# A change to a kernel

A Trainium2 kernel in raw Bass. Each change is traced through the code before it is run; then its result is given, and at the end why.

## The inputs

From the reference program:

~~~python
kernel_name = 'mk_gnn_preln_d2_gnn_r8_a77a34'
~~~

The reference program's inputs, by name, type and shape:

~~~text
x: float32 [12500, 64]
src: int32 [412500]
dst: int32 [412500]
edge_attr_16: float32 [412500, 16]
L0_gnn_W: float32 [64, 64]
L0_gnn_b: float32 [64]
L1_gnn_W_l: float32 [64, 64]
L1_gnn_b_l: float32 [64]
L1_gnn_W_r: float32 [64, 64]
L1_gnn_b_r: float32 [64]
L1_gnn_W_e: float32 [16, 64]
L1_gnn_att: float32 [4, 16]
L1_gnn_bias: float32 [64]
L1_gnn_gamma: float32 [64]
L1_gnn_beta: float32 [64]
~~~

## The kernel

This version passes the check below. Parts that the changes do not touch are left out, as marked.

~~~python
import concourse.bass as bass
from concourse import mybir
from contextlib import ExitStack
F32 = mybir.dt.float32
BF16 = mybir.dt.bfloat16
I32 = mybir.dt.int32
I16 = mybir.dt.int16
ALU = mybir.AluOpType
ACT = mybir.ActivationFunctionType
AX = mybir.AxisListType
ENG = mybir.EngineType
N = 12500
E = 412500
C = 64
H = 4
HC = C // H
ED = 16
T = 128
GT = 8
SLOTS = 4
GE = GT * T
BODIES = -(-E // (SLOTS * GE))
GROUPS = BODIES * SLOTS
BLK = -(-(GROUPS * GT) // T)
TILES = BLK * T
NP, NJ = 125, 100
JC = 4
CHUNKS = NJ // JC
NW = N + T
CD = C + H
BIG = 1.0e38
SLOPE = 0.2
LN_EPS = 1e-5
BN_EPS = 1e-5
DEN_EPS = 1e-16
PARTS = 5
JP = NJ // PARTS
JE = 10
ENDS = NJ // JE
REAL = -(-E // T)
SLOTS0 = 3
FG = 2 * SLOTS0
K = 29
DW = 6
PIECES = [range(k, min(k + 8, K)) for k in range(0, K, 8)]
HI = -(-N // T)
FAST = -(-REAL // (FG * GT + K))
DENSE0 = FAST * FG * GT
DENSE = FAST * K
assert DENSE0 + DENSE <= TILES
def gnn_kernel(nc, x, src_cols, dst_rows, dst_cols, first_dst, last_dst, edge_rows, w0, b0, w_l, b_l, w_r, b_r, w_e,
               att, bias, gamma, beta, out):
    ctx = ExitStack()
    with ctx:
        def sb(name, shape, dt=F32):
            return ctx.enter_context(nc.sbuf_tensor(name, shape, dt))
        def pb(name, shape, dt=F32):
            return ctx.enter_context(nc.psum_tensor(name, shape, dt))
        def sem(name):
            return ctx.enter_context(nc.semaphore(name))
        def dram(name, shape, dt=F32):
            return nc.dram_tensor(name, shape, dt, kind="Internal").ap()
        loc_rows = dram("loc_rows", [TILES, T], BF16)
        start_rows = dram("start_rows", [TILES, H, T], BF16)
        agg_table = dram("agg_table", [N, C])
        xl_table = dram("xl_table", [N, C])
        xr_table = dram("xr_table", [NW, 3, C], BF16)
        xs = sb("xs", [NP, NJ * C])
        hs_all = sb("hs", [T, NJ * C])
        hs = hs_all[0:NP, :]
        arena = sb("arena", [T, NW])
        acc0 = arena[0:C, :]
        acc1 = arena[0:CD, :]
        loc = sb("loc", [T, TILES], BF16)
        lastm = sb("lastm", [T, TILES], BF16)
        alone = sb("alone", [CD, TILES], BF16)
        open_ = sb("open_", [CD, TILES], BF16)
        cont = open_[0:H, :]
        wide = sb("wide", [CD, TILES], BF16)
        by_tiles = sb("by_tiles", [C + 1, TILES], BF16)
        place_row = by_tiles[GT * H:GT * H + 1, :].bitcast(I16)
        chain = by_tiles[0:H, :]
        base_row = by_tiles[C:C + 1, :].bitcast(I16)
        sizes = dict(g=SLOTS * GT * C, oh=2 * GE, xrw=SLOTS * GT * 3 * C // 2, oht=GE, msg=2 * GT * CD,
                     lr=GT * C, locr=SLOTS * GE // 2, ea=SLOTS * T, start=SLOTS * (T + 2) // 2)
        RING = SLOTS * GT * C + 2 * GE + HI * 3 * C // 2
        assert RING >= sum(sizes.values())
        ring = sb("ring", [T, RING])
        offs, at = {}, 0
        for key, size in sizes.items():
            offs[key] = at
            at += size
        def piece(key):
            return ring[:, offs[key]:offs[key] + sizes[key]]
        gbuf = piece("g").rearrange("p (s t c) -> p s t c", s=SLOTS, t=GT)
        xrw = piece("xrw").bitcast(BF16).rearrange("p (s t k c) -> p s t k c", s=SLOTS, t=GT, k=3)
        oht = piece("oht").bitcast(BF16).rearrange("p (b e) -> p b e", b=2)
        oh = piece("oh").rearrange("p (b t n) -> p b t n", b=2, t=GT)
        msg = piece("msg").rearrange("p (b t c) -> p b t c", b=2, t=GT)
        lr = piece("lr")
        locr = piece("locr").bitcast(BF16).rearrange("p (s e) -> p s e", s=SLOTS)
        eat = piece("ea").rearrange("p (s e) -> p s e", s=SLOTS)
        start = piece("start").bitcast(BF16).rearrange("p (s e) -> p s e", s=SLOTS)
        idx = sb("idx", [T, SLOTS, GT], I32)
        lg = sb("lg", [T, GT * H])
# ... lines 106 to 114 left out
        before = sb("before", [H, GT])
# ... lines 116 to 122 left out
        counts = hs_all[:, 0:T * HI // 2].bitcast(BF16)
        counts_w = hs_all[:, 0:T * HI // 2]
        lo_hot = hs_all[:, T * HI // 2:T * HI // 2 + T].bitcast(BF16).rearrange("p (b l) -> p b l", b=2)
        key_hot = small[:, :].bitcast(BF16).rearrange("p (b k) -> p b k", b=2)
# ... lines 127 to 187 left out
        def blocks(ap):
            return ap.rearrange("p (b e) -> p b e", e=T)
# ... lines 190 to 212 left out
        def acc_to(c):
            return ps_s[0:NP, c % 2, GE // 2:GE // 2 + JC * C]
# ... lines 215 to 249 left out
        keep_set, drop_set = sem("keep_set"), sem("drop_set")
        xsum_set, stage_in, split_a, split_v, acc_zero = (
            sem("xsum_set"), sem("stage_in"), sem("split_a"), sem("split_v"), sem("acc_zero"))
        src_in, low_set, keys_set, hot_set, built, zeroed, zeroed_v, added, kept = (
            sem("src_in"), sem("low_set"), sem("keys_set"), sem("hot_set"), sem("built"), sem("zeroed"), sem("zeroed_v"), sem("added"), sem("kept"))
        dense_made, part_set, half_set, dsum_set, dsum_t, dense_set = (
            sem("dense_made"), sem("part_set"), sem("half_set"), sem("dsum_set"), sem("dsum_t"), sem("dense_set"))
# ... lines 257 to 274 left out
        N_CONST = 14
        N_W = 10 + GT
        COUNTS = -(-(NJ + 1) // GT)
        def wait(eng, s, value):
            if not isinstance(value, int) or value > 0:
                eng.wait_ge(s, value)
        def each_body(eng, body):
            body(0)
            with eng.Fori(1, BODIES - 1) as i:
                body(i)
            body(BODIES - 1)
        def behind(i, s, lag):
            g = i * SLOTS + s - lag
            if isinstance(i, int) and not 0 <= g < GROUPS:
                return None
            return g, (s - lag) % SLOTS, i + (s - lag) // SLOTS
        def chunks_of(q):
            return range(q * JP // JC, (q + 1) * JP // JC) if 0 <= q < PARTS else ()
        def in_registers(engine, row, start, count, largest):
            return nc.values_load_multi_w_load_instructions(
                row[0:1, bass.ds(start, count)], engines=[engine], min_val=0, max_val=largest,
                skip_runtime_bounds_check_because="dst holds node numbers, and the flag bounds the rest")[1]
        def tile_bases(engine, g):
            return in_registers(engine, base_row, g * GT, GT, N)
        def either(eng, engine, fast, general):
            eng.wait_ge(flags_set, 1)
            allowed = nc.values_load_multi_w_load_instructions(
                flag_i[0:1, 0:1], engines=[engine], min_val=0, max_val=1,
                skip_runtime_bounds_check_because="the flag is 0 or 1")[1][0]
            with eng.If(allowed == 1):
                fast()
            with eng.Else():
                general()
        def fast_bodies(eng, body):
            body(0)
            with eng.Fori(1, FAST - 1) as i:
                body(i)
            body(FAST - 1)
        def before_group(i, s):
            return None if isinstance(i, int) and i * FG + s == 0 else i * FG + s - 1
        def rounds(i, s):
            return i * (FG // SLOTS0) + s // SLOTS0 + 1
        block = ctx.enter_context(nc.Block())
        @block.sync
        def _(sp):
# ... lines 320 to 324 left out
            def layer0(i, slots=range(SLOTS)):
                for s in slots:
                    wait(sp, gathered[0][s], i * (16 * GT))
                    sp.dma_start(idx[:, s, :], src_cols[:, bass.ds((i * SLOTS + s) * GT, GT)]).then_inc(idx_in[0][s], 16)
# ... lines 329 to 338 left out
            sp.wait_ge(xsum_set, 1)
            sp.dma_start(stage[:, 0:HI - 1, :], agg_table[0:(HI - 1) * T, :].rearrange("(h l) c -> l h c", l=T)).then_inc(stage_in, 16)
            sp.dma_start(stage[0:N - (HI - 1) * T, HI - 1, :], agg_table[(HI - 1) * T:N, :]).then_inc(stage_in, 16)
            def fast0(i):
                first, last = (isinstance(i, int) and i == at for at in (0, FAST - 1))
                for s in range(SLOTS0 if first else 0, FG):
                    slot = s % SLOTS0
                    wait(sp, gathered[0][slot], (rounds(i, s) - 1) * (16 * GT))
                    sp.dma_start(idx[:, slot, :], src_cols[:, bass.ds((i * FG + s) * GT, GT)]).then_inc(idx_in[0][slot], 16)
                    if s == SLOTS0 and not last:
                        sp.wait_ge(keys_set, i + 1)
                        sp.dma_start(src_d[:], src_cols[:, bass.ds(DENSE0 + (i + 1) * K, K)]).then_inc(src_in, 16)
            def general0():
                layer0(0, range(SLOTS0, SLOTS))
                with sp.Fori(1, BODIES - 1) as i:
                    layer0(i)
                layer0(BODIES - 1)
            either(sp, ENG.SP, lambda: fast_bodies(sp, fast0), general0)
            for c in range(CHUNKS):
                sp.wait_ge(xl_kept, c + 1)
# ... lines 359 to 364 left out
            for b in range(2):
                sp.wait_ge(lr_out[b], 32 * len(range(b, CHUNKS, 2)))
            def layer1(i):
                for s in range(SLOTS):
                    g = i * SLOTS + s
                    wait(sp, gathered[1][s], i * (16 * GT))
                    if isinstance(i, int) and i == 0:
                        sp.wait_ge(gather_done, 1)
                    sp.dma_start(idx[:, s, :], src_cols[:, bass.ds(g * GT, GT)]).then_inc(idx_in[1][s], 16)
                    bases = tile_bases(ENG.SP, g)
                    wait(sp, g_made, g - SLOTS + 1)
                    wait(sp, segmax_set, g - SLOTS + 1)
# ... lines 377 to 381 left out
                    for t in range(GT):
                        sp.dma_start(xrw[:, s, t], xr_table[bass.ds(bases[t], T)]).then_inc(xrw_in[s], 16)
            each_body(sp, layer1)
            for q in range(PARTS):
# ... lines 386 to 390 left out
        def _(pool):
# ... lines 392 to 407 left out
            for k in range(COUNTS):
                wait(pool, counted, k - 1)
                for t in range(min(GT, NJ + 1 - k * GT)):
                    j = k * GT + t
                    g.indirect_dma_start(out=found[:, k % 2, t, :], out_offset=None, in_=dst_rows,
                                         in_offset=bass.IndirectOffsetOnAxis(ap=rowidx[:, j:j + 1], axis=0)
                                         ).then_inc(found_in[k % 2], 16)
            def gather(layer, n, s, rnd, table, ready, used, slots=SLOTS):
                wait(pool, used, n - slots + 1)
                pool.wait_ge(idx_in[layer][s], 16 * rnd)
                pool.wait_ge(*ready)
                pool.sem_inc(slot_free, 1)
                for t in range(GT):
                    g.indirect_dma_start(out=gbuf[:, s, t, :], out_offset=None, in_=table,
                                         in_offset=bass.IndirectOffsetOnAxis(ap=idx[:, s, t:t + 1], axis=0)
                                         ).then_inc(gathered[layer][s], 16)
            def gather0(n, s, rnd, slots):
                gather(0, n, s, rnd, agg_table, (table_out, 16 * PARTS), summed[0], slots)
            pool.wait_ge(counted, COUNTS)
            either(pool, ENG.Pool,
                   lambda: fast_bodies(pool, lambda i: [gather0(i * FG + s, s % SLOTS0, rounds(i, s), SLOTS0) for s in range(FG)]),
                   lambda: each_body(pool, lambda i: [gather0(i * SLOTS + s, s, i + 1, SLOTS) for s in range(SLOTS)]))
            for b in range(2):
                pool.wait_ge(lr_out[b], 32 * len(range(b, CHUNKS, 2)))
            each_body(pool, lambda i: [gather(1, i * SLOTS + s, s, i + 1, xl_table, (lr_out[0], 32 * len(range(0, CHUNKS, 2))),
                                              msg_set) for s in range(SLOTS)])
        @block.vector
        def _(dve):
            v = nc.vector
            steps = [0]
            def link(ins):
                steps[0] += 1
                ins.then_inc(v_step, 1)
                dve.wait_ge(v_step, steps[0])
# ... lines 442 to 474 left out
            dve.wait_ge(rows_ps, 1)
            link(v.tensor_scalar(rowblk[:], ps_g[0:NP, 0, 0:NJ + 1], -1.0, 0.0, ALU.add, ALU.max))
            v.tensor_copy(rowidx[:], rowblk[:]).then_inc(rows_set, 1)
            def count(k):
                n = min(GT, NJ + 1 - k * GT)
                at = slice(k * GT, k * GT + n)
                dve.wait_ge(found_in[k % 2], sum(16 * min(GT, NJ + 1 - r * GT) for r in range(k % 2, k + 1, 2)))
                wait(dve, counted, k)
                link(v.tensor_tensor(less[:, 0:n, :], found[:, k % 2, 0:n, :],
                                     node_f[:, at].unsqueeze(2).to_broadcast([NP, n, T]), ALU.is_lt))
                v.tensor_reduce(below[:, at], less[:, 0:n, :], AX.X, ALU.add).then_inc(counted, 1)
# ... lines 486 to 501 left out
            v.scalar_tensor_tensor(hs3, hs3, 0.0, rstd[:].unsqueeze(2).to_broadcast([NP, NJ, C]),
                                   ALU.max, ALU.mult).then_inc(h_set, 1)
            count(3)
            dve.wait_ge(dstt_in, 16)
# ... lines 506 to 508 left out
            count(4)
            v.tensor_copy(base_row, first_all[C:C + 1, :])
            v.tensor_tensor(blocks(loc_b), blocks(dst_f), base.unsqueeze(2).to_broadcast([T, BLK, T]),
                            ALU.subtract).then_inc(loc_set, 1)
# ... lines 513 to 522 left out
            supers = first_all[:, DENSE0:DENSE0 + DENSE].rearrange("p (b k) -> p b k", k=K)
            v.tensor_reduce(flag[:, 0:1], equal_all[0:1, DENSE0:DENSE0 + DENSE], AX.X, ALU.max)
            v.tensor_reduce(flag[:, 1:2], equal_all[0:1, DENSE0:REAL - 1], AX.X, ALU.min)
            link(v.tensor_tensor(mean[0:1, 0:FAST], supers[0:1, :, K - 1], supers[0:1, :, 0], ALU.subtract))
            link(v.tensor_reduce(flag[:, 2:3], mean[0:1, 0:FAST], AX.X, ALU.max))
            count(7)
            v.tensor_scalar(flag[:, 0:1], flag[:, 0:1], float(DW - 1), None, ALU.is_le)
            v.tensor_scalar(flag[:, 1:2], flag[:, 1:2], 1.0, None, ALU.is_ge)
            link(v.tensor_scalar(flag[:, 2:3], flag[:, 2:3], float(T - DW), None, ALU.is_le))
            link(v.tensor_reduce(flag[:, 3:4], flag[:, 0:3], AX.X, ALU.min))
            v.tensor_copy(flag_i[:], flag[:, 3:4])
            link(v.scalar_tensor_tensor(alone[:, 1:TILES], equal_all[:, 0:TILES - 1], 0.0, open_[:, 1:TILES],
# ... lines 535 to 566 left out
            def onehot(layer, g, b, start=0, size=GT):
                if start == 0:
                    wait(dve, summed[layer], g - 1)
                at, tiles = bass.ds(g * GT + start, size), slice(start, start + size)
                v.tensor_tensor(oh[:, b, tiles, 0:T - 1], loc[:, at].unsqueeze(2).to_broadcast([T, size, T - 1]),
                                iota_b[:, 0:T - 1].unsqueeze(1).to_broadcast([T, size, T - 1]), ALU.is_equal)
                last = v.tensor_copy(oh[:, b, tiles, T - 1], lastm[:, at])
                if start + size == GT:
                    last.then_inc(oh_set[layer], 1)
            def windows(b, rows):
                return ps_s[0:rows, b, :].rearrange("p (t n) -> p t n", n=T)
            def carry_lasts(layer, w, b, rows):
                dve.wait_ge(summed[layer], w + 1)
                v.tensor_copy(lastsum[0:rows, b, 1:GT + 1], windows(b, rows)[:, :, T - 1])
                v.tensor_copy(lastsum[0:rows, b, 0:1], lastsum[0:rows, 1 - b, GT:GT + 1]).then_inc(lastsum_set[layer], 1)
            def carry_wide(layer, w, b, rows):
                dve.wait_ge(lastsum_set[layer], w + 1)
                v.tensor_tensor(windows(b, rows)[:, :, T - 1], windows(b, rows)[:, :, T - 1], wide[0:rows, bass.ds(w * GT, GT)],
                                ALU.mult).then_inc(firsts_set[layer], 1)
            def keeps(layer, w, b, rows, which):
                return (alone, open_)[which][0:rows, bass.ds(w * GT, GT)] if layer == 0 else keep[:, b, which, :]
            def carry_drop(layer, w, b, rows):
                if layer == 1:
                    dve.wait_ge(drop_set, w + 1)
                dve.wait_ge(lastsum_set[layer], w + 1)
                v.tensor_tensor(joined[0:rows, :], keeps(layer, w, b, rows, 1), lastsum[0:rows, b, 0:GT],
                                ALU.mult).then_inc(prior_set[layer], 1)
            def carry_own(layer, w, b, rows):
                dve.wait_ge(prior_set[layer], w + 1)
                v.tensor_tensor(joined[0:rows, :], joined[0:rows, :], windows(b, rows)[:, :, 0], ALU.add).then_inc(joined_set[layer], 1)
            def carry_scan(layer, w, b, rows):
                dve.wait_ge(joined_set[layer], w + 1)
                wait(dve, firsts_sb[layer], w)
                v.tensor_tensor_scan(firsts[0:rows, b, :], keeps(layer, w, b, rows, 0), joined[0:rows, :],
                                     firsts[0:rows, 1 - b, GT - 1:GT], ALU.mult, ALU.add).then_inc(firsts_sb[layer], 1)
            def carry_firsts(layer, w, b, rows):
                dve.wait_ge(firsts_sb[layer], w + 1)
                v.tensor_copy(windows(b, rows)[:, :, 0], firsts[0:rows, b, :]).then_inc(firsts_set[layer], 1)
            def carry0(w, b):
                def step1():
                    carry_lasts(0, w, b, C)
                    carry_wide(0, w, b, C)
                    carry_drop(0, w, b, C)
                return [step1, lambda: carry_own(0, w, b, C), lambda: carry_scan(0, w, b, C),
                        lambda: carry_firsts(0, w, b, C)]
            def split_table():
                for h in range(2):
                    at = slice(h * HI // 2, (h + 1) * HI // 2)
                    dve.wait_ge(split_a, h + 1)
                    v.tensor_tensor(stage[:, at], stage[:, at], table3[:, at, 0, :], ALU.subtract).then_inc(split_v, 1)
                for h in range(2):
                    at = slice(h * HI // 2, (h + 1) * HI // 2)
                    dve.wait_ge(split_a, h + 3)
                    dve.wait_ge(split_v, h + 1)
                    v.tensor_tensor(table3[:, at, 2, :], stage[:, at], table3[:, at, 1, :], ALU.subtract).then_inc(split_v, 1)
            def keys(i):
                dve.wait_ge(src_in, 16 * (i + 1))
                v.tensor_scalar(lo_i[:], src_d[:], T - 1, None, ALU.bitwise_and).then_inc(low_set, 1)
                v.tensor_scalar(hi_i[:], src_d[:], T.bit_length() - 1, None, ALU.arith_shift_right).then_inc(low_set, 1)
                dve.wait_ge(low_set, 2 * i + 2)
                v.tensor_copy(lo_f[:], lo_i[:])
                v.scalar_tensor_tensor(key_f[:], loc[:, bass.ds(DENSE0 + i * K, K)], float(HI), hi_i[:],
                                       ALU.mult, ALU.add).then_inc(keys_set, 1)
                dve.wait_ge(keys_set, i + 1)
            def hot(i, k):
                wait(dve, built, i * K + k - (1 if k > 0 else 0))
                v.tensor_scalar(lo_hot[:, k % 2, :], iota_b[:], lo_f[:, k:k + 1], None, ALU.is_equal)
                v.tensor_scalar(key_hot[:, k % 2, :], iota_k[:], key_f[:, k:k + 1], None, ALU.is_equal).then_inc(hot_set, 1)
            def add_first(i, k, place):
                to = counts[:, bass.ds(place, HI)]
                if k == 0:
                    dve.wait_ge(zeroed, i + 1)
                    dve.wait_ge(zeroed_v, i + 1)
                dve.wait_ge(built, i * K + k + 1)
                wait(dve, kept, i * K + k)
                wait(dve, added, i * K + k)
                v.tensor_tensor(to, to, built_to[k % 2][:, 0, 0:HI], ALU.add).then_inc(added, 1)
            def dense_rows(i):
                dve.wait_ge(part_set, i + 1)
                v.tensor_tensor(part3, dense_ps[:, 1, :], part3, ALU.add).then_inc(half_set, 1)
                dve.wait_ge(half_set, i + 1)
                wait(dve, dsum_t, i)
                v.tensor_tensor(dsum[:, C:2 * C], dense_ps[:, 0, :], part3, ALU.add).then_inc(dsum_set, 1)
            def dense_add(i):
                first = in_registers(ENG.DVE, base_row, DENSE0 + i * K, 1, N)[0]
                to = acc0b[:, bass.ds(first, T)]
                dve.wait_ge(acc_zero, 1)
                wait(dve, dense_set, i)
                dve.wait_ge(dsum_t, i + 1)
                v.tensor_tensor(to, to, dense_t[C:2 * C, :], ALU.add).then_inc(dense_set, 1)
            def clear():
                v.memset(counts_w[:, T * HI // 4:], 0.0).then_inc(zeroed_v, 1)
            def fast0(i):
                last = isinstance(i, int) and i == FAST - 1
                for s in range(FG):
                    piece = PIECES[s] if s < len(PIECES) else ()
                    if piece:
                        places = in_registers(ENG.DVE, place_row, i * K + piece[0], len(piece), (T - DW) * HI)
                    w = before_group(i, s)
                    steps = carry0(w, (s - 1) % 2) if w is not None else []
                    for r in range(max(6, len(piece))):
                        if r < len(steps):
                            steps[r]()
                        if r in (4, 5) and not (last and s == FG - 1):
                            onehot(0, i * FG + s + 1, (s + 1) % 2, (r - 4) * GT // 2, GT // 2)
                        if r < len(piece):
                            add_first(i, piece[r], places[r])
                            if piece[r] + 2 < K:
                                hot(i, piece[r] + 2)
                    if s == len(PIECES) and not last:
                        keys(i + 1)
                        hot(i + 1, 0)
                        hot(i + 1, 1)
                dense_rows(i)
                if not last:
                    clear()
                dense_add(i)
            def fast_loop():
                split_table()
                keys(0)
                onehot(0, 0, 0)
                dve.wait_ge(split_v, 4)
                clear()
                hot(0, 0)
                hot(0, 1)
                fast_bodies(dve, fast0)
                for step in carry0(FAST * FG - 1, 1):
                    step()
                dve.wait_ge(dense_set, FAST)
                dve.sem_inc(dense_done, 1)
            def layer0(i, s):
                n, w = behind(i, s, 0), behind(i, s, 1)
                if n is not None:
                    onehot(0, n[0], s % 2)
                if w is not None:
                    for step in carry0(w[0], w[1] % 2):
                        step()
            def general_loop():
                each_body(dve, lambda i: [layer0(i, s) for s in range(SLOTS)])
                layer0(BODIES, 0)
                dve.sem_inc(dense_done, 1)
            either(dve, ENG.DVE, fast_loop, general_loop)
            dve.wait_ge(gather_done, 1)
            v.memset(h_turn[C:C + 1], 1.0).then_inc(ones_row, 1)
            def add_sums(q):
                for c in chunks_of(q):
                    dve.wait_ge(acc_t, c + 1)
                    for k in range(JC):
                        j = c * JC + k
                        last = v.scalar_tensor_tensor(xs3[:, j, :], acc_to(c)[:, k * C:(k + 1) * C], dinv[:, j:j + 1],
                                                      xs3[:, j, :], ALU.mult, ALU.add)
                    last.then_inc(x1_set, 1)
            def centre(q):
                at = slice(q * JP, (q + 1) * JP)
                dve.wait_ge(x1_set, (q + 1) * JP // JC)
                link(v.tensor_reduce(mean[:, at], xs3[:, at, :], AX.X, ALU.add))
                link(v.tensor_scalar(mean[:, at], mean[:, at], 1.0 / C, None, ALU.mult))
                v.tensor_tensor(hs3[:, at, :], xs3[:, at, :], mean[:, at].unsqueeze(2).to_broadcast([NP, JP, C]),
                                ALU.subtract).then_inc(cent1_set, 1)
            def variance(q):
                at = slice(q * JP, (q + 1) * JP)
                dve.wait_ge(sq1_set, q + 1)
                link(v.tensor_reduce(rstd[:, at], squares1[:, q % 2], AX.X, ALU.add))
                v.tensor_scalar(rstd[:, at], rstd[:, at], 1.0 / C, None, ALU.mult).then_inc(var_set, 1)
            def normed(q):
                at = slice(q * JP, (q + 1) * JP)
                dve.wait_ge(std_set, q + 2)
                link(v.reciprocal(rstd[:, at], rstd[:, at]))
                dve.wait_ge(cent1_set, q + 1)
                v.scalar_tensor_tensor(hs3[:, at, :], hs3[:, at, :], 0.0, rstd[:, at].unsqueeze(2).to_broadcast([NP, JP, C]),
                                       ALU.max, ALU.mult).then_inc(h_set, 1)
            def split_xr(c):
                b = c % 2
                xr_ps = ps_g[0:NP, b, :].rearrange("p (j k) -> p j k", j=JC)[:, :, C:2 * C]
                dve.wait_ge(parts_set, 3 * c + 2)
                v.tensor_tensor(xr_rest[:, b], xr_ps, xr_parts[:, b, :, 0, :], ALU.subtract).then_inc(rest_set, 1)
                dve.wait_ge(parts_set, 3 * c + 3)
                dve.wait_ge(rest_set, c + 1)
                v.tensor_tensor(xr_parts[:, b, :, 2, :], xr_rest[:, b], xr_parts[:, b, :, 1, :],
                                ALU.subtract).then_inc(xr_kept, 1)
# ... lines 747 to 757 left out
            def one_hot_t(n, s, rnd):
                dve.wait_ge(edge_in[s], 48 * (rnd + 1))
                wait(dve, g_made, n - 1)
                v.tensor_scalar(oht[:, s % 2, :], locr[:, s, :], part_f[:, 0:1], None, ALU.is_equal).then_inc(oht_set, 1)
# ... lines 762 to 766 left out
            def layer1(i, s):
# ... lines 768 to 773 left out
                if y is not None:
# ... lines 775 to 777 left out
                    dve.wait_ge(lt_made, y + 1)
                    v.tensor_tensor_scan(fwd[:], start[0:GT * H, ys, 0:T], lt_ps, -BIG, ALU.add, ALU.max).then_inc(fwd_set, 1)
                if w is not None:
                    w, wb = w[0], w[1] % 2
# ... lines 782 to 807 left out
                if y is not None:
                    dve.wait_ge(carry_set, y + 1)
                    dve.wait_ge(tails_made, y + 1)
                    v.tensor_tensor_scan(runmax[:, 1:GT + 1], chain[:, bass.ds(y * GT, GT)], tails_ps, runmax[:, 0:1],
                                         ALU.min, ALU.max).then_inc(runmax_set, 1)
                if w is not None:
                    carry_firsts(1, w, wb, CD)
                if y is not None:
                    dve.wait_ge(runmax_set, y + 1)
                    v.tensor_tensor(before[:], runmax[:, 0:GT], cont[:, bass.ds(y * GT, GT)], ALU.min).then_inc(before_set, 1)
                    dve.wait_ge(before_set, y + 1)
                    v.tensor_tensor(beforex[:].rearrange("k (t h) -> k t h", h=H), before[:].unsqueeze(2).to_broadcast([H, GT, H]),
# ... lines 820 to 828 left out
                if n is not None:
                    dve.wait_ge(row_set, n + 1)
                    v.scalar_tensor_tensor(lr, lr, SLOPE, lr, ALU.mult, ALU.max).then_inc(leaky_set, 1)
                if y is not None:
                    dve.wait_ge(hist_set, y + 1)
                    v.tensor_tensor_scan(fwd[:], start[0:GT * H, ys, 0:T], lt_ps, hist[:, 0:1], ALU.add, ALU.max).then_inc(fwdh_set, 1)
                if n is not None:
                    dve.wait_ge(leaky_set, n + 1)
                    v.tensor_tensor(lr.rearrange("p (t c) -> p t c", t=GT), lr.rearrange("p (t c) -> p t c", t=GT),
                                    att_s[:].unsqueeze(1).to_broadcast([T, GT, C]), ALU.mult).then_inc(prod_set, 1)
                if y is not None:
                    dve.wait_ge(fwdh_set, y + 1)
                    v.tensor_tensor_scan(segmax[:, ::-1], start[0:GT * H, ys, 1:T + 1][:, ::-1], fwd[:, ::-1], -BIG,
                                         ALU.add, ALU.max).then_inc(segmax_set, 1)
                if ahead is not None:
                    one_hot_t(*ahead)
# ... lines 845 to 854 left out
            def num(c):
                return ps_s[0:NP, c % 2, :].rearrange("p (k e) -> p k e", k=2)[:, :, 0:JE // 2 * CD].rearrange(
                    "p k (j d) -> p k j d", d=CD)
            def rden_of(c):
                return rden[:, c % 2].rearrange("p (k j) h -> p k j h", k=2)
# ... lines 860 to 878 left out
            def sum_squares(q):
                dve.wait_ge(sq_set, q + 1)
                v.tensor_reduce(sq_sum[:, q, :], sq[:, q % 2, :].rearrange("p (j c) -> p c j", c=C), AX.X,
                                ALU.add).then_inc(sqsum_set, 1)
# ... lines 883 to 894 left out
            def finish(q):
                at = slice(q * JP, (q + 1) * JP)
                dve.wait_ge(gelu_set, q + 1)
                v.tensor_tensor(hs3[:, at, :], y3[:, at, :], xs3[:, at, :], ALU.add).then_inc(y_done, 1)
# ... lines 899 to 906 left out
        def _(act):
# ... lines 908 to 931 left out
            a.activation(hs[:, (CHUNKS - 1) * JC * C:], ps_g[0:NP, (CHUNKS - 1) % 2, 0:JC * C], ACT.Copy).then_inc(lin_kept, 1)
            act.wait_ge(deg_set, 1)
            a.activation(dinv[:], dinv[:], ACT.Sqrt, bias=ones[0:NP, 0:1]).then_inc(root_set, 1)
            def keep_sums(layer, w, b, rows, acc, tiles=range(GT), bases=None):
                if bases is None:
                    bases = tile_bases(ENG.Activation, w)
                act.wait_ge(firsts_set[layer], 2 * w + 2)
                for t in tiles:
                    wait(act, acc_set[layer], w * GT + t)
                    act.wait_ge(flags_set, 1)
                    a.activation(acc[:, bass.ds(bases[t], T)], ps_s[0:rows, b, t * T:(t + 1) * T],
                                 ACT.Copy).then_inc(acc_set[layer], 1)
            act.wait_ge(flags_set, 1)
            a.activation(arena[:, :], zero1[:, 0:1].to_broadcast([T, NW]), ACT.Copy).then_inc(acc_zero, 1)
            act.wait_ge(acc_zero, 1)
            def split_table():
                act.wait_ge(stage_in, 32)
                act.wait_ge(loc_out, 16)
                act.wait_ge(start_out, 16 * H)
                for k in range(2):
                    for h in range(2):
                        at = slice(h * HI // 2, (h + 1) * HI // 2)
                        wait(act, split_v, h + 1 if k == 1 else 0)
                        a.activation(table3[:, at, k, :], stage[:, at], ACT.Copy).then_inc(split_a, 1)
            def clear():
                a.activation(counts_w[:, 0:T * HI // 4], zero1[:, 0:1].to_broadcast([T, T * HI // 4]), ACT.Copy).then_inc(zeroed, 1)
            def keep_counts(i, k, place):
                if k == 0:
                    act.wait_ge(zeroed, i + 1)
                    act.wait_ge(zeroed_v, i + 1)
                wait(act, kept, i * K + k)
                act.wait_ge(built, i * K + k + 1)
                act.wait_ge(flags_set, 1)
                a.activation(counts[:, bass.ds(place + HI, (DW - 1) * HI)], built_to[k % 2][:, 1, 0:(DW - 1) * HI],
                             ACT.Copy).then_inc(kept, 1)
            def dense_part(i):
                act.wait_ge(dense_made, i + 1)
                wait(act, dsum_t, i)
                a.activation(part3, dense_ps[:, 2, :], ACT.Copy).then_inc(part_set, 1)
            def fast0(i):
                last = isinstance(i, int) and i == FAST - 1
                for s in range(FG):
                    w = before_group(i, s)
                    piece = PIECES[s] if s < len(PIECES) else ()
                    if piece:
                        places = in_registers(ENG.Activation, place_row, i * K + piece[0], len(piece), (T - DW) * HI)
                    if w is not None:
                        bases = tile_bases(ENG.Activation, w)
                    for r in range(max(GT // 2 + 3, len(piece))):
                        if r < len(piece):
                            keep_counts(i, piece[r], places[r])
                        if w is not None and 3 <= r < GT // 2 + 3:
                            keep_sums(0, w, (s - 1) % 2, C, acc0, range(2 * r - 6, 2 * r - 4), bases)
                dense_part(i)
                if not last:
                    clear()
            def fast_loop():
                split_table()
                act.wait_ge(split_v, 4)
                clear()
                fast_bodies(act, fast0)
                keep_sums(0, FAST * FG - 1, 1, C, acc0)
                act.wait_ge(acc_set[0], FAST * FG * GT)
                act.sem_inc(gather_done, 1)
            def layer0(i, s):
                w = behind(i, s, 1)
                if w is not None:
                    keep_sums(0, w[0], w[1] % 2, C, acc0)
            def general_loop():
                each_body(act, lambda i: [layer0(i, s) for s in range(SLOTS)])
                layer0(BODIES, 0)
                act.wait_ge(acc_set[0], GROUPS * GT)
                act.sem_inc(gather_done, 1)
            either(act, ENG.Activation, fast_loop, general_loop)
            def square(q):
                act.wait_ge(cent1_set, q + 1)
                wait(act, var_set, q)
                a.activation(squares1[:, q % 2].rearrange("p j c -> p (j c)"), hs[:, q * JP * C:(q + 1) * JP * C],
                             ACT.Square).then_inc(sq1_set, 1)
            def root(q):
                at = slice(q * JP, (q + 1) * JP)
                act.wait_ge(var_set, q + 2)
                a.activation(rstd[:, at], rstd[:, at], ACT.Sqrt, bias=eps_ln[:, 0:1]).then_inc(std_set, 1)
            def turned(c):
                act.wait_ge(h1_t, c + 1)
                wait(act, lr_ps, c - 1)
                a.activation(h_turn[0:C, c % 2].rearrange("p k q -> p (k q)"), ps_s[0:C, c % 2, 0:JC * NP],
                             ACT.Copy).then_inc(h1t_set, 1)
            def split(c):
                b = c % 2
                rows = ps_g[0:NP, b, :].rearrange("p (j k) -> p j k", j=JC)
                act.wait_ge(lr_ps, c + 1)
                wait(act, lr_out[b], 32 * (c // 2))
                a.activation(lr_keep[:, b], rows[:, :, 0:C], ACT.Copy).then_inc(xl_kept, 1)
                a.activation(xr_parts[:, b, :, 0, :], rows[:, :, C:2 * C], ACT.Copy).then_inc(parts_set, 2)
                act.wait_ge(rest_set, c + 1)
                a.activation(xr_parts[:, b, :, 1, :], xr_rest[:, b], ACT.Copy).then_inc(parts_set, 1)
            for q in range(PARTS + 2):
                if q < PARTS:
                    square(q)
                if 1 <= q <= PARTS:
                    root(q - 1)
                for c in chunks_of(q - 2):
                    turned(c)
                    if c > 0:
                        split(c - 1)
            split(CHUNKS - 1)
            def layer1(i, s):
                y, w = behind(i, s, 1), behind(i, s, 3)
                if w is not None:
                    keep_sums(1, w[0], w[1] % 2, CD, acc1)
                if y is not None:
                    y = y[0]
                    act.wait_ge(diff_set, y + 1)
                    wait(act, ext_made, 2 * y)
                    a.activation(expt[:], diff[:], ACT.Exp).then_inc(exp_set, 1)
            each_body(act, lambda i: [layer1(i, s) for s in range(SLOTS)])
            for s in range(3):
                layer1(BODIES, s)
# ... lines 1051 to 1061 left out
        def _(pe):
# ... lines 1063 to 1065 left out
            for k in range(BLK):
                m.matmul(ps_g[0:NP, 0, 0:NJ + 1], in_b[:, k, :], jlt[:, k, :], start=(k == 0), stop=False)
                last = m.matmul(ps_g[0:NP, 0, 0:NJ + 1], ge_b[:, k, 0:NP], ones_b[:, 0:NJ + 1], start=False, stop=(k == BLK - 1))
            last.then_inc(rows_ps, 1)
            def turn_rows(c, to):
                for k in range(JC):
                    last = m.transpose(ps_s[0:C, c % 2, k * NP:(k + 1) * NP], hs3[:, c * JC + k, :], ident[0:NP, 0:NP])
                last.then_inc(to, 1)
            pe.wait_ge(rows_set, 1)
            pe.wait_ge(h_set, 1)
            for c in range(CHUNKS + 1):
# ... lines 1077 to 1079 left out
                if c > 0:
                    d = c - 1
                    pe.wait_ge(ht_set, d + 1)
                    wait(pe, lin_kept, d - 1)
                    for k in range(JC):
                        last = m.matmul(ps_g[0:NP, d % 2, k * C:(k + 1) * C], h_turn[0:C, d % 2, k, :], w0_s[:], start=True, stop=True)
                    last.then_inc(lin_ps, 1)
            def sums(layer, g, b, rows, rows_of, tiles=range(GT)):
                if tiles[0] == 0:
                    pe.wait_ge(oh_set[layer], g + 1)
                    wait(pe, acc_set[layer], (g - 1) * GT)
                for t in tiles:
                    last = m.matmul(ps_s[0:rows, b, t * T:(t + 1) * T], rows_of(t), oh[:, b, t, :], start=True, stop=True)
                if tiles[-1] == GT - 1:
                    last.then_inc(summed[layer], 1)
            def layer0(i, s):
                pe.wait_ge(gathered[0][s], 16 * GT * (i + 1))
                sums(0, i * SLOTS + s, s % 2, C, lambda t: gbuf[:, s, t, :])
            def build(i, k):
                pe.wait_ge(hot_set, i * K + k + 1)
                for s in (added, kept):
                    wait(pe, s, i * K + k - (1 if k > 0 else 0))
                if k == 1:
                    wait(pe, dense_set, i)
                m.matmul(built_to[k % 2][:, 0, 0:HI], lo_hot[:, k % 2, :], key_hot[:, k % 2, 0:HI], start=True, stop=True)
                m.matmul(built_to[k % 2][:, 1, 0:(DW - 1) * HI], lo_hot[:, k % 2, :], key_hot[:, k % 2, HI:DW * HI],
                         start=True, stop=True).then_inc(built, 1)
            def dense(i, between):
                by_hi = counts.rearrange("p (d h) -> p h d", h=HI)
                pe.wait_ge(added, i * K + K)
                pe.wait_ge(kept, i * K + K)
                for h in range(HI):
                    if h == HI // 4:
                        between()
                    last = m.matmul(dense_ps.rearrange("p k c -> p (k c)"), by_hi[:, h, :], table3[:, h].rearrange("p k c -> p (k c)"),
                                    start=(h == 0), stop=(h == HI - 1))
                last.then_inc(dense_made, 1)
            def dense_turn(i):
                pe.wait_ge(consts_f, 1)
                pe.wait_ge(dsum_set, i + 1)
                m.transpose(dense_t, dsum[:], ident[:]).then_inc(dsum_t, 1)
            def gathered_sums(i, s, tiles):
                if tiles[0] == 0:
                    pe.wait_ge(gathered[0][s % SLOTS0], 16 * GT * rounds(i, s))
                sums(0, i * FG + s, s % 2, C, lambda t: gbuf[:, s % SLOTS0, t, :], tiles)
            def fast0(i):
                for s, piece in enumerate(PIECES):
                    for r in range(max(GT // 2, len(piece))):
                        if r < len(piece):
                            build(i, piece[r])
                        if r < GT // 2:
                            gathered_sums(i, s, range(2 * r, 2 * r + 2))
                dense(i, lambda: gathered_sums(i, len(PIECES), range(GT)))
                dense_turn(i)
                for s in range(len(PIECES) + 1, FG):
                    gathered_sums(i, s, range(GT))
            either(pe, ENG.PE, lambda: fast_bodies(pe, fast0), lambda: each_body(pe, lambda i: [layer0(i, s) for s in range(SLOTS)]))
            pe.wait_ge(gather_done, 1)
            pe.wait_ge(dense_done, 1)
            def product(d):
                pe.wait_ge(h1t_set, d + 1)
                wait(pe, xl_kept, d - 1)
                wait(pe, xr_kept, d - 1)
                for k in range(JC):
                    last = m.matmul(ps_g[0:NP, d % 2, k * 2 * C:(k + 1) * 2 * C], h_turn[:, d % 2, k, :], wlr[:], start=True, stop=True)
                last.then_inc(lr_ps, 1)
            pe.wait_ge(ones_row, 1)
            for q in range(PARTS + 2):
                for c in chunks_of(q):
                    wait(pe, x1_set, c - 1)
                    for k in range(JC):
                        last = m.matmul(acc_to(c)[:, k * C:(k + 1) * C], acc0_n[:, c * JC + k, :], ident2[:], start=True, stop=True)
                    last.then_inc(acc_t, 1)
                for c in chunks_of(q - 2):
                    pe.wait_ge(h_set, q)
                    wait(pe, h1t_set, c - 1)
                    turn_rows(c, h1_t)
                    if c > 0:
                        product(c - 1)
            product(CHUNKS - 1)
            pe.wait_ge(xl_kept, CHUNKS)
            pe.wait_ge(xr_kept, CHUNKS)
            def layer1(i, s):
                n, y, z = (behind(i, s, lag) for lag in (0, 1, 2))
                if y is not None:
                    y, ys, yr = y
                    pe.wait_ge(consts_f, 1)
                    pe.wait_ge(logits_set, y + 1)
                    wait(pe, diff_set, y)
                    m.transpose(lt_ps, lg[:], ident[:]).then_inc(lt_made, 1)
                if z is not None:
                    z, zs, zr = z
                    zb = zs % 2
                    pe.wait_ge(consts_f, 1)
                    pe.wait_ge(exp_set, z + 1)
                    m.transpose(ext_ps, expt[:, 0:T], ident[0:GT * H, 0:GT * H]).then_inc(ext_made, 1)
                    pe.wait_ge(consts_f, 1)
                    pe.wait_ge(resc_set, z + 1)
                    m.matmul(resc_ps, by_chan[:], resc[:], start=True, stop=True).then_inc(ext_made, 1)
                if n is not None:
                    n = n[0]
                    pe.wait_ge(consts_f, 1)
                    pe.wait_ge(edge_in[s], 48 * (i + 1))
                    wait(pe, row_set, n)
                    m.matmul(rows_to, eat[:, s, :], web[:], start=True, stop=False)
                if y is not None:
                    pe.wait_ge(consts_f, 1)
                    pe.wait_ge(tails_set, y + 1)
                    m.matmul(tails_ps, by_head[:], tails[:], start=True, stop=True).then_inc(tails_made, 1)
                if n is not None:
                    pe.wait_ge(consts_f, 1)
                    pe.wait_ge(oht_set, n + 1)
                    pe.wait_ge(xrw_in[s], 16 * GT * (i + 1))
                    for t in range(GT):
                        for k in range(3):
                            last = m.matmul(rows_to[:, t * C:(t + 1) * C], oht[:, s % 2, t * T:(t + 1) * T], xrw[:, s, t, k, :],
                                            start=False, stop=(t == GT - 1 and k == 2))
                    last.then_inc(g_made, 1)
                if y is not None:
                    pe.wait_ge(consts_f, 1)
                    pe.wait_ge(beforex_set, y + 1)
                    m.matmul(hist_ps, beforex[:], ones[0:H, 0:1], start=True, stop=True).then_inc(hist_made, 1)
                if z is not None:
                    pe.wait_ge(msg_set, z + 1)
# ... lines 1204 to 1224 left out
_INS = ["x", "src_cols", "dst_rows", "dst_cols", "first_dst", "last_dst", "edge_rows", "L0_gnn_W", "L0_gnn_b", "L1_gnn_W_l",
# ... lines 1226 to 1228 left out
    def tiles(a, pad):
        padded = _np.full((TILES * T,) + a.shape[1:], pad, a.dtype)
        padded[:E] = a
        return padded.reshape((TILES, T) + a.shape[1:])
# ... lines 1233 to 1240 left out
def kernel(**inputs):
# ... lines 1242 to 1244 left out
    laid = lay_out(inputs)
    nc = _bacc.Bacc("TRN2", target_bir_lowering=False, num_devices=1)
    arrays, args = {}, []
    for name in _INS:
        a = laid[name]
        arrays[f"in_{name}_dram"] = a
        args.append(nc.dram_tensor(f"in_{name}_dram", a.shape, _mybir.dt.from_np(a.dtype), kind="ExternalInput").ap())
    args.append(nc.dram_tensor("out_dram", (N, C), F32, kind="ExternalOutput").ap())
# ... lines 1253 to 1256 left out
~~~

## The check

Each version is built for the chip and then run in the instruction-level simulator with its race detector on. The run must end, and the outputs must be finite and agree with the reference within bounds. A version can fail by a data race, a semaphore race, a deadlock, NaN or inf, wrong values, a read of memory that it has not written, or a refusal by the build. The simulator fills memory that was never written with NaN and refuses most reads of bytes that still belong to an earlier tile.

## Change 1, to the kernel above

~~~diff
--- before.py
+++ after.py
@@ -42,7 +42,9 @@
 FG = 2 * SLOTS0
 K = 29
 DW = 6
-PIECES = [range(k, min(k + 8, K)) for k in range(0, K, 8)]
+COUNTED = 4
+PIECES = [range(K * s // COUNTED, K * (s + 1) // COUNTED) for s in range(COUNTED)]
+LATE = 3
 HI = -(-N // T)
 FAST = -(-REAL // (FG * GT + K))
 DENSE0 = FAST * FG * GT
@@ -632,6 +634,7 @@
                 wait(dve, built, i * K + k - (1 if k > 0 else 0))
                 v.tensor_scalar(lo_hot[:, k % 2, :], iota_b[:], lo_f[:, k:k + 1], None, ALU.is_equal)
                 v.tensor_scalar(key_hot[:, k % 2, :], iota_k[:], key_f[:, k:k + 1], None, ALU.is_equal).then_inc(hot_set, 1)
+            half = counts_w[:, T * HI // 4:].bitcast(BF16)
             def add_first(i, k, place):
                 to = counts[:, bass.ds(place, HI)]
                 if k == 0:
@@ -654,8 +657,11 @@
                 wait(dve, dense_set, i)
                 dve.wait_ge(dsum_t, i + 1)
                 v.tensor_tensor(to, to, dense_t[C:2 * C, :], ALU.add).then_inc(dense_set, 1)
-            def clear():
-                v.memset(counts_w[:, T * HI // 4:], 0.0).then_inc(zeroed_v, 1)
+            def clear(first=False):
+                if first:
+                    v.memset(half, 0.0).then_inc(zeroed_v, 1)
+                else:
+                    v.tensor_scalar(half, half, 0.0, None, ALU.mult).then_inc(zeroed_v, 1)
             def fast0(i):
                 last = isinstance(i, int) and i == FAST - 1
                 for s in range(FG):
@@ -686,7 +692,7 @@
                 keys(0)
                 onehot(0, 0, 0)
                 dve.wait_ge(split_v, 4)
-                clear()
+                clear(first=True)
                 hot(0, 0)
                 hot(0, 1)
                 fast_bodies(dve, fast0)
@@ -975,13 +981,20 @@
                     piece = PIECES[s] if s < len(PIECES) else ()
                     if piece:
                         places = in_registers(ENG.Activation, place_row, i * K + piece[0], len(piece), (T - DW) * HI)
+                    none_left = s == 0 or s > COUNTED or (isinstance(w, int) and w == 0)
+                    late = 0 if none_left else LATE
+                    turn = []
                     if w is not None:
-                        bases = tile_bases(ENG.Activation, w)
-                    for r in range(max(GT // 2 + 3, len(piece))):
+                        turn += [(w - 1, s % 2, t) for t in range(GT - late, GT)]
+                        turn += [(w, (s - 1) % 2, t) for t in range(GT if s >= COUNTED else GT - LATE)]
+                        bases = in_registers(ENG.Activation, base_row, w * GT - late, len(turn), N)
+                    for r in range(max(len(piece), late, len(turn) - late + 3)):
                         if r < len(piece):
                             keep_counts(i, piece[r], places[r])
-                        if w is not None and 3 <= r < GT // 2 + 3:
-                            keep_sums(0, w, (s - 1) % 2, C, acc0, range(2 * r - 6, 2 * r - 4), bases)
+                        at = r if r < late else r - 3 + late
+                        if (r < late or r >= 3) and at < len(turn):
+                            g, b, t = turn[at]
+                            keep_sums(0, g, b, C, acc0, [t], {t: bases[at]})
                 dense_part(i)
                 if not last:
                     clear()
@@ -1001,6 +1014,7 @@
                 each_body(act, lambda i: [layer0(i, s) for s in range(SLOTS)])
                 layer0(BODIES, 0)
                 act.wait_ge(acc_set[0], GROUPS * GT)
+                act.wait_ge(stage_in, 32)
                 act.sem_inc(gather_done, 1)
             either(act, ENG.Activation, fast_loop, general_loop)
             def square(q):
@@ -1124,11 +1138,11 @@
                 sums(0, i * FG + s, s % 2, C, lambda t: gbuf[:, s % SLOTS0, t, :], tiles)
             def fast0(i):
                 for s, piece in enumerate(PIECES):
-                    for r in range(max(GT // 2, len(piece))):
+                    for r in range(max(LATE + GT // 2, len(piece))):
                         if r < len(piece):
                             build(i, piece[r])
-                        if r < GT // 2:
-                            gathered_sums(i, s, range(2 * r, 2 * r + 2))
+                        if 0 <= r - LATE < GT // 2:
+                            gathered_sums(i, s, range(2 * (r - LATE), 2 * (r - LATE) + 2))
                 dense(i, lambda: gathered_sums(i, len(PIECES), range(GT)))
                 dense_turn(i)
                 for s in range(len(PIECES) + 1, FG):
~~~

### Trace

1. The hunks in order.
   - Constants: `PIECES` is recut, and `COUNTED` and `LATE` are new.
   - DVE: `half` is a BF16 view of the upper half of `counts_w`. `clear` becomes a memset the first time and a multiply by 0.0 afterwards.
   - `fast_loop` calls `clear(first=True)`.
   - Act `fast0`: the last three tiles of a group may be copied one step later. This touches `ps_s`, `acc0`, `acc_set`, `firsts_set` and `base_row`.
   - Act `general_loop` gains a wait on `stage_in`.
   - PE `fast0`: gathered sums start at round 3.

2. `PIECES`. With K = 29 and COUNTED = 4 the cuts are 0, 7, 14, 21, 29, giving lengths 7, 7, 7, 8. Every k from 0 to 28 appears once, in order, and `len(PIECES)` is still 4. DVE, Act and PE share the list. DVE runs `hot(i, piece[r] + 2)` up to k = 28, and keys for the next body still come at s == 4. Each `in_registers` start, i*29 + 0, 7, 14 or 21, matches its piece's first k.

3. Does the Act loop cover each tile once, in order?
   - Body 0, s=0: w is None, so `turn` is empty and nothing is copied.
   - s=1: w=0, late=0, group 0 tiles 0..4 at rounds 3..7.
   - s=2: w=1, late=3. Rounds 0..2 take group 0 tiles 5..7, and rounds 3..7 take group 1 tiles 0..4. s=3 has the same form.
   - s=4: w=3, three tiles of group 2, then all eight of group 3, with `len(turn)` = 11. The range bound is 11-3+3 = 11, so `at` ends at 10.
   - s=5: w=4, late=0, eight tiles, rounds 3..10, `at` 0..7.
   - Middle body, s=0: w=6i-1, five tiles. Its last three come at s=1, where w is symbolic, so late=3.
   - Last body: s=5 finishes group 250 of 0..251, since FAST is ceil(3223/77) = 42. The printed tail copies all of group 251.
   
   The order is strictly ascending, so `wait(act, acc_set[layer], w * GT + t)` always names the number already issued.

4. Bases and buffers. The load starts at `w * GT - late`. For w=1 that is 5, and entries 5,6,7,8..12 pair with group 0 tiles 5..7 and group 1 tiles 0..4. The dictionary `{t: bases[at]}` serves `bases[t]`. Group w-1 = 6i+s-2 has parity s%2, which matches the tuple. The largest simultaneous register need is 7+8 = 15 at s=1 or 2 and 8+8 = 16 at s=3, no more than the former 16. The 11-entry load at s=4 has no places beside it.

5. Can PE overwrite a late tile? Each half of `ps_s` is 1024 fp32, two banks. PE sums for group g wait `acc_set >= (g-1)*GT`. For g=2 that is 8, which includes group 0 tiles 5..7. These sums write buffer g%2, just emptied. The PSUM page of the Trainium skill makes a bank shared by two engines at one moment an error. Here DVE's carry for g-1 and Act's late tiles for g-2 use different buffers. Act touches g-1 only after `firsts_set >= 2*w + 2`, which follows both `carry_wide` and `carry_firsts`. No overlap opens.

6. Does the delay form a cycle? Take body i, s=2.
   - PE builds pieces 0..3 of the step, then waits for group g-2. Act supplies those tiles at rounds 0..2, each after `keep_counts` for piece 0..2, which need only builds already issued. Their `firsts_set` level was reached a step earlier.
   - `build` for round 3 waits for `added` and `kept` up to two pieces back, so Act and DVE rounds 0..1 suffice.
   - Act round 3 waits for DVE `carry_firsts` at round 3. DVE round 0 waits for `summed` of g-1, finished by PE in the preceding step's rounds 3..6. DVE hot for piece 4 waits for builds through piece 2. No wait points back at a later PE sum.
   
   The piece of 8 gives PE rounds 0..7, and the sums still occupy 3..6.

7. At the dense part, PE needs `added` and `kept` at i*K+K, issued by s=3 on both engines. Group 6i+4 inside `between` needs group 6i+2 complete, and Act copies its last three tiles in the first rounds of s=4 without needing dense. Group 6i+5 follows `dense_turn`, which needs DVE `dense_rows` and Act `dense_part`. Those come after s=5, which uses groups up to 6i+4, all summed. Group 6i+5 itself needs group 6i+3, done at s=4.
   - Next body, s=0: PE needs all of group 6i+4. Act copied eight tiles at s=5.
   - s=1: PE needs group 6i+5 complete. Act gives it in rounds 0..2.
   
   Pool's slot release still follows `summed`, with no new wait there.

8. `clear`. HI = 98, so `counts_w` is 6272 words and `half` covers words 3136..6271, 6272 BF16 elements, the same bytes as the old memset. Multiplication now reads the old bytes: could they be NaN? The first pass is the memset, and later contents are counts, finite and non-negative, so the product is 0. Act covers 0..3135, as before. A legal SBUF `tensor_scalar` with exact in-place overlap has each element read at its own place. The VectorE page's warning concerns partial overlaps, and this one is full.

9. Is the new read ordered? DVE `clear` follows `dense_rows`, which waits `part_set`. That comes after `dense_made`, for which PE waited on all `added` and `kept`. So DVE's own adds and Act's copies have landed, and PE has finished reading. The next add waits `zeroed_v >= i + 1`: one increment per clear, 42 in total, with the last body skipping. Whether a left-out line gives `half` another meaning cannot be seen. The printed lines do not use it elsewhere.

10. `act.wait_ge(stage_in, 32)`. SP issues two loads of 16 each before `either`, on both paths. The total is 32 and the full count is awaited, so the DMA page's warning about intermediate values does not apply. The wait can be met in the general path and only delays `gather_done`.

11. Weighing. The coverage, order and waits for late tiles close, as do the bank reuse and the zeroing. The riskiest new access is Act's late read of `ps_s` tiles 5..7 beside PE's next sums, closed by `wait(pe, acc_set[layer], (g - 1) * GT)`. The remaining doubt lies in left-out PSUM placements and builder behaviour. The forecast is a pass.

Verdict before the run: it passes the check (chance of passing: 87 in 100).

### Result

The version passed the check.

## Why change 1 passed

A near version failed with a semaphore race:

~~~text
SemaphoreRace: The program ends on core 0 but no engine of the core is ordered after these semaphore increments. Wait for each on core 0 before the program ends (a plain Pool drain also waits for Pool's own DMAs):
  semaphore $168 stage_in: SP (I-80) (incremented it to 32)
~~~

From that version to this one:

~~~diff
--- before.py
+++ after.py
@@ -41,5 +41,5 @@
 SLOTS0 = 3
 FG = 2 * SLOTS0
-K = 33
+K = 29
 DW = 6
 COUNTED = 4
@@ -982,9 +982,10 @@
                     if piece:
                         places = in_registers(ENG.Activation, place_row, i * K + piece[0], len(piece), (T - DW) * HI)
-                    early = s == 0 or s == len(PIECES) + 1
-                    late = 0 if early or (isinstance(w, int) and w == 0) else LATE
-                    turn = [] if w is None else [(w - 1, s % 2, t) for t in range(GT - late, GT)] + [
-                        (w, (s - 1) % 2, t) for t in range(GT if s >= len(PIECES) else GT - LATE)]
+                    none_left = s == 0 or s > COUNTED or (isinstance(w, int) and w == 0)
+                    late = 0 if none_left else LATE
+                    turn = []
                     if w is not None:
+                        turn += [(w - 1, s % 2, t) for t in range(GT - late, GT)]
+                        turn += [(w, (s - 1) % 2, t) for t in range(GT if s >= COUNTED else GT - LATE)]
                         bases = in_registers(ENG.Activation, base_row, w * GT - late, len(turn), N)
                     for r in range(max(len(piece), late, len(turn) - late + 3)):
@@ -1014,4 +1015,5 @@
                 layer0(BODIES, 0)
                 act.wait_ge(acc_set[0], GROUPS * GT)
+                act.wait_ge(stage_in, 32)
                 act.sem_inc(gather_done, 1)
             either(act, ENG.Activation, fast_loop, general_loop)
~~~

The easiest place to break was the end of `stage_in`. SP issues two `stage` loads of 16 each before `either`, on both paths. The fast path waits in Act's `split_table` with `act.wait_ge(stage_in, 32)`. The general path calls no `split_table`, so its only printed wait is the added `act.wait_ge(stage_in, 32)` before `gather_done`. The near version lacked it, and the message names `stage_in`, incremented to 32, with no engine ordered after it. The deciding rule comes from the message: some engine must be ordered after every DMA's increment before the program ends.

The near version must have taken the general path, since on the fast path Act's `split_table` waits for all 32. The likely reason is K. The flag requires a span of at most `T - DW` = 122 nodes between tile K-1 and tile 0. With E/N = 33 edges per node, K = 33 gives about 32*128/33 = 124 nodes, and K = 29 about 28*128/33 = 109. The kernel before the change also lacks the general wait. K = 29, by keeping it on the fast path, likely protected it. So this pass likely does not exercise the new wait. The repair changes both K and the wait, and the run does not separate them; the rewritten `turn` lines select the same tiles as before.

On the fast path the late tiles hold because copies stay in ascending order, and PE's `wait(pe, acc_set[layer], (g - 1) * GT)` keeps group g out of its buffer until group g-2 is copied.

On a chip. No chip run of this version is shown, and a pass in the simulator leaves that open.

The trace in hindsight. The forecast was right. Steps 3, 5, 6 and 7 decided it for the fast path; their tile ranges, the 42 bodies and the `acc_set` levels recount correctly.

Step 10 is false where it says the wait "only delays `gather_done`". It is the general path's only printed wait on `stage_in`, and it orders the two increments, total 32, before the program ends. The trace never asked which path runs or who consumed `stage_in` without this line.

If the run took the fast path, as the estimate for K = 29 suggests, the pass settles the order of late copies, bank reuse and the multiply that clears `half`; the general path uses neither the late copies nor that multiply. Step 9 left open whether left-out lines reuse `half`; the run showed no fault there. Step 11's doubt about left-out PSUM placements is likewise answered only for that path.

To carry over. When a transfer is issued before a data-dependent branch, check that on each path some engine is ordered after its full semaphore count before the program ends. When a size such as K enters the flag, check which branch the inputs then take.
